# A change to a kernel

A Trainium2 kernel in raw Bass. Each change is traced through the code before it is run; then its result is given, and at the end why.

## The inputs

From the reference program:

~~~python
kernel_name = 'mk_gnn_preln_d4_gnn_r64_3d1b52'
~~~

The reference program's inputs, by name, type and shape:

~~~text
x: float32 [100000, 64]
src: int32 [50000]
dst: int32 [50000]
edge_attr_64: float32 [50000, 64]
L0_gnn_W3: float32 [128, 64]
L0_gnn_b3: float32 [128]
L0_gnn_W4: float32 [64, 128]
L0_gnn_b4: float32 [64]
L1_gnn_W: float32 [64, 64]
L1_gnn_b: float32 [64]
L1_gnn_eps: float32 []
L2_gnn_attn_w: float32 [1, 128]
L2_gnn_temp: float32 [9]
~~~

## The kernel

This version passes the check below. Parts that the changes do not touch are left out, as marked.

~~~python
_N, _E, _D = 100000, 50000, 64
def _build(nc, x, src, dst, edge_attr, W3, b3, W4, b4, W1, b1, eps, attn_w, temp, out):
    import math
    from contextlib import ExitStack
    import concourse.bass as bass
    from concourse import mybir
    f32, f16, i32 = mybir.dt.float32, mybir.dt.float16, mybir.dt.int32
    ALU = mybir.AluOpType
    ACT = mybir.ActivationFunctionType
    AXX = mybir.AxisListType.X
    ds = bass.ds
    P = 128
    N, E, D = _N, _E, _D
    HID = W3.shape[0]
    CH = 14
    NCH = 28
    COLS = CH * NCH
    EP = P * COLS
# ... lines 19 to 21 left out
    FC = COLS
    XC = COLS + 2
    AW = D + 3
    REG = EP + 1
    ZERO = EP
    TILE = P * CH
    NT = -(-N // TILE)
    assert NT % 2 == 0
    LOB = 1024
    NHI = -(-N // LOB)
    PAD = 1 << 20
    BIG = 1 << 22
# ... lines 34 to 37 left out
    K3 = 10
# ... lines 39 to 41 left out
    with ctx:
        def sb(name, shape, dt=f32):
            return ctx.enter_context(nc.sbuf_tensor(name, shape, dt))
        def sem(name):
            return ctx.enter_context(nc.semaphore(name))
        def dram(name, shape, dt=f32):
            return nc.dram_tensor(name, shape, dt, kind="Internal").ap()
        tab_a = dram("tab_a", [N + EP, D])
        tab_b = dram("tab_b", [N + EP, D])
        tab_c = dram("tab_c", [N + EP, D])
        tab_d = dram("tab_d", [N + REG, AW])
        tab_e = dram("tab_e", [N + REG, D])
        alt_d = dram("alt_d", [REG, AW])
# ... lines 55 to 60 stand in the diff
        dstI = sb("dstI", [P, COLS], i32)
        nextI = sb("nextI", [P, COLS], i32)
        prevI = sb("prevI", [P, COLS], i32)
        dst_gat = sb("dst_gat", [P, COLS], i32)
        dst_tab = sb("dst_tab", [P, COLS], i32)
        dst_out = sb("dst_out", [P, COLS], i32)
        idxA = sb("idxA", [P, COLS], i32)
        idxC = sb("idxC", [P, COLS], i32)
        seatI = nextI
        seatf = sb("seatf", [P, COLS])
        place = sb("place", [P, COLS])
# ... lines 72 to 75 left out
        front = sb("front", [P, COLS])
        after = sb("after", [P, COLS])
# ... lines 78 to 84 stand in the diff
        tmpA = sb("tmpA", [P, COLS])
        tmpB = sb("tmpB", [P, COLS])
# ... lines 87 to 89 left out
        fr = sb("fr", [P, 8])
        fidx = sb("fidx", [P, 8], i32)
        F_DST, F_SEAT, F_TAB, F_SEAT_W, F_TAB_W, F_OUT = range(6)
        allcT = sb("allcT", [P, P])
        c0T = sb("c0T", [P, P])
# ... lines 95 to 109 left out
        mixb = sb("mixb", [P, K3 + 1])
        wk = sb("wk", [P, 1])
        lneps = sb("lneps", [P, 1])
        zrow = sb("zrow", [1, AW])
        G = sb("G", [P, 2, CH, AW])
        idxs = sb("idxs", [P, 2, CH], i32)
        vals = sb("vals", [P, 2, CH, 2])
        look = sb("look", [P, 2, CH, 4])
        xin = sb("xin", [P, 2, CH, D])
# ... lines 119 to 124 left out
        U = shared[0:HID, 0:SL].rearrange("p (h q n) -> p h q n", h=2, q=CH // 2)
# ... lines 126 to 129 left out
        agg = sb("agg", [P, CH, D])
# ... lines 131 to 139 left out
        chn = sb("chn", [P, 4, CH])
# ... lines 141 to 144 left out
        FR = sb("FR", [P, 2, AW])
# ... lines 146 to 148 left out
        MF = sb("MF", [P, P + 1])
# ... lines 150 to 155 stand in the diff
        hot_hi = half[:, 3 * LOB:3 * LOB + 2 * P].rearrange("p (a b) -> p a b", a=2)
# ... lines 157 to 163 left out
        HP = ctx.enter_context(nc.psum_tensor("HP", [P, 4, 512], f32))
        TR1 = ctx.enter_context(nc.psum_tensor("TR1", [P, 1024], f32))
        MI = HP[:, 3, :]
        HI = HP[:, 0:2, :]
# ... lines 168 to 173 left out
        dve_step = sem("dve_step")
        pool_step = sem("pool_step")
# ... lines 176 to 179 left out
        look_ready = sem("look_ready")
# ... lines 181 to 186 stand in the diff
        gathered3 = [sem("gathered3_0"), sem("gathered3_1")]
        used = [sem("used0"), sem("used1")]
# ... lines 189 to 191 left out
        raw_stored = [sem("raw_stored0"), sem("raw_stored1")]
# ... lines 193 to 195 left out
        x_loaded = [sem("x_loaded0"), sem("x_loaded1")]
        x_free = [sem("x_free0"), sem("x_free1")]
# ... lines 198 to 214 left out
        f_gathered = sem("f_gathered")
# ... lines 216 to 225 stand in the diff
                self.eng, self.reg = eng, eng.alloc_register(name)
                eng.reg_mov(self.reg, start)
            def more(self, n):
                self.eng.reg_add(self.reg, self.reg, n)
                return self.reg
            def skip(self, n):
                self.eng.reg_add(self.reg, self.reg, n)
        FIRST = 1
        sp_waited, pool_waited, pe_waited = sem("sp_waited"), sem("pool_waited"), sem("pe_waited")
        def cols(t, c, n=CH):
            return t[:, ds(c * n, n)]
        def seats(table, first, c):
            return table[first:first + EP, :].rearrange("(p j) f -> p j f", p=P)[:, ds(c * CH, CH), :]
        def nodes(table, first):
            return table[ds(first, TILE), :].rearrange("(p j) f -> p j f", p=P)
        def wide(t, n=D):
            return t.unsqueeze(2).to_broadcast([t.shape[0], t.shape[1], n])
        def flat_rows(t, R):
# ... lines 244 to 249 stand in the diff
            r_used = [Reached(sp, f"sp_used{s}", FIRST) for s in (0, 1)]
            r_xf = [Reached(sp, f"sp_xf{s}", FIRST) for s in (0, 1)]
# ... lines 252 to 270 left out
            sp.dma_start(prevI[0:1, 1:COLS], dst[0:COLS - 1].unsqueeze(0)).then_inc(loaded, 16)
            sp.dma_start(prevI[1:B, :], dst[COLS - 1:B * COLS - 1].rearrange("(p j) -> p j", j=COLS))\
                .then_inc(loaded, 16)
            sp.dma_start(prevI[B:P, 0:LASTP + 1], dst[B * COLS - 1:E].unsqueeze(0)).then_inc(loaded, 16)
            sp.dma_start(ea_last[0:LASTP, :], edge_attr[B * COLS:E, :]).then_inc(ea_padded, 16)
# ... lines 276 to 281 stand in the diff
                for s in (0, 1):
                    sp.wait_ge(gathered[s], r_gat[s].more(16 * CH))
                    sp.sem_inc(sp_waited, 1)
                    sp.dma_start(X[:, ds((2 * i + s) * CH, CH), :], G[:, s, :, 0:D]).then_inc(x_kept[s], 16)
# ... lines 286 to 297 stand in the diff
                r_xf[s].skip(1)
                sp.dma_start(xin[:, s, :, :], nodes(x, TILES[NT - 2 + s])).then_inc(x_loaded[s], 16)
            for s in (0, 1):
                sp.wait_ge(x_free[s], r_xf[s].reg)
# ... lines 302 to 307 stand in the diff
                if k == "c":
                    sp.wait_ge(ea_padded, 32)
                sp.wait_ge(stored[k], r_st[k].more(16 * NCH))
                sp.sem_inc(sp_waited, 1)
                sp.wait_ge(f_stored, r_fs.more(16))
                sp.sem_inc(sp_waited, 1)
                with sp.Fori(0, NCH // 2) as i:
                    for s in (0, 1):
# ... lines 316 to 320 left out
                        if k == "c":
# ... lines 322 to 324 left out
                            sp.dma_start(ea[112:B, s, :, :], ev[112:B, ds(c * CH, CH), :])\
                                .then_inc(ea_loaded[s], 16)
# ... lines 327 to 332 stand in the diff
            r_used = [Reached(pool, f"pool_used{s}", FIRST) for s in (0, 1)]
            r_xk = [Reached(pool, f"pool_xk{s}", FIRST) for s in (0, 1)]
            r_raw = [Reached(pool, f"pool_raw{s}", FIRST) for s in (0, 1)]
            r_sc = [Reached(pool, f"pool_sc{s}") for s in (0, 1)]
            r_lk = [Reached(pool, f"pool_lk{s}") for s in (0, 1)]
            r_fg = Reached(pool, "pool_fg")
            r_fr = Reached(pool, "pool_fr")
# ... lines 340 to 344 left out
            def last_row(table):
                pool.reg_add(bound, zero, table.shape[0] - 1)
            def gather(to, table, index, s):
                pool.indirect_dma_start(to, None, table, bass.IndirectOffsetOnAxis(ap=index, axis=0),
                                        bounds_check=bound, oob_is_err=False).then_inc(s, 16)
            def scatter(table, index, frm, s):
                pool.indirect_dma_start(table, bass.IndirectOffsetOnAxis(ap=index, axis=0), frm, None,
                                        bounds_check=bound, oob_is_err=False).then_inc(s, 16)
# ... lines 353 to 402 left out
            with pool.Fori(0, NCH // 2) as i:
                for s in (0, 1):
# ... lines 405 to 408 left out
                    for j in range(CH):
                        gather(look[:, s, j, :], lookup, idxs[:, s, j:j + 1], looked[s])
                for s in (0, 1):
                    c = 2 * i + s
# ... lines 413 to 423 stand in the diff
                        pool.wait_ge(used[s], r_used[s].reg)
                        pool.sem_inc(pool_waited, 1)
                        r_used[s].skip(1)
                        pool.wait_ge(raw_stored[s], r_raw[s].reg)
                        pool.sem_inc(pool_waited, 1)
# ... lines 429 to 435 left out
            def front_sums(table, col, W):
                for s in (0, 1):
                    pool.wait_ge(raw_stored[s], r_raw[s].reg)
                    pool.sem_inc(pool_waited, 1)
                last_row(table)
                gather(FR[:, 0, 0:W], table, fidx[:, col:col + 1], f_gathered)
            def front_rows(table, col, frm):
                pool.wait_ge(f_ready, r_fr.more(1))
                pool.sem_inc(pool_waited, 1)
                last_row(table)
                scatter(table, fidx[:, col:col + 1], frm, f_stored)
                pool.wait_ge(f_stored, r_fs.more(16))
                pool.sem_inc(pool_waited, 1)
# ... lines 449 to 495 left out
            pool.wait_ge(stored["e"], r_stored["e"].more(16 * NCH))
            pool.sem_inc(pool_waited, 1)
            pool.wait_ge(dense_stored["e"][0], FIRST + 16 * NT // 2)
            pool.wait_ge(dense_stored["e"][1], FIRST + 16 * NT // 2)
# ... lines 500 to 514 stand in the diff
            last_row(out)
            with pool.Fori(0, NCH // 2) as i:
                for s in (0, 1):
                    pool.wait_ge(final_ready[s], r_fin[s].more(1))
                    pool.sem_inc(pool_waited, 1)
# ... lines 520 to 526 left out
                    for j in range(CH):
                        scatter(out, idxs[:, s, j:j + 1], G[:, s, j, 0:D], scattered[s])
            scatter(out, fidx[:, F_OUT:F_OUT + 1], X[:, FC, :], final_stored)
            for s in (0, 1):
# ... lines 531 to 536 stand in the diff
            r_var = Reached(act, "act_var")
            r_rows = Reached(act, "act_rows")
            r_raw = Reached(act, "act_raw")
# ... lines 540 to 570 left out
            def store_raw(to, s, W):
                act.wait_ge(raw_ready, r_raw.more(1))
                act.dma_start(to, G[:, s, :, 0:W]).then_inc(raw_stored[s], 16)
# ... lines 574 to 675 left out
            with act.Fori(0, K2 // 2):
                for table, first in ((alt_d, 0), (tab_d, N)):
# ... lines 678 to 684 left out
                    nc.scalar.activation(fm[:, 6:8], fm[:, 4:6], ACT.Exp).then_inc(exp_ready, 1)
            with act.Fori(0, NCH) as c:
# ... lines 687 to 697 stand in the diff
            r_mix = Reached(pe, "pe_mix")
# ... lines 699 to 736 left out
            def turn_one(to, frm, n):
                pe.wait_ge(to_turn, r_turn.more(1))
                pe.sem_inc(pe_waited, 1)
                nc.tensor.transpose(to, frm, ident[0:n, 0:n]).then_inc(turned, 1)
# ... lines 741 to 765 left out
            def dense_products(s):
                pe.wait_ge(rows_ready, r_rows.more(1))
                pe.sem_inc(pe_waited, 1)
                hidden(row_ac[s], CH, TR_OF[s])
            def dense_linear(s):
                pe.wait_ge(rows_ready, r_rows.more(1))
                pe.sem_inc(pe_waited, 1)
                linear(row_ac[s], CH, TR_OF[s], w1Te)
            dense_products(0)
            dense_linear(0)
            dense_products(1)
            r_rows.skip(1)
            dense_linear(1)
            with pe.Fori(0, NT // 2 - 1):
                dense_products(0)
                r_rows.skip(2)
                dense_linear(0)
                dense_products(1)
                r_rows.skip(2)
                dense_linear(1)
            def carry_turns(W):
                turn_one(MI[0:W, 0:P], carry[:, 0:W], P)
                turn_one(MI[:, 128:128 + W], IT[0:W, :], W)
            with pe.Fori(0, NCH):
# ... lines 790 to 809 left out
            with pe.Fori(0, K2):
                turn_one(MI[0:AW, 0:P], mrep[:, :], P)
                turn_one(MI[0:AW, 0:P], carry[:, :], P)
# ... lines 813 to 819 stand in the diff
            v = nc.vector
            r_sd = Reached(dve, "dve_sd")
# ... lines 822 to 834 left out
            def nth():
                steps[0] += 1
                return steps[0]
            def fresh():
                dve.sem_clear(dve_step)
                steps[0] = 0
# ... lines 841 to 845 left out
            v.memset(dstI[:, :], PAD)
            v.memset(nextI[:, :], PAD)
# ... lines 848 to 853 stand in the diff
            dve.wait_ge(dve_step, nth())
            dve.sem_inc(zeros_ready, 1)
            for k, w in enumerate(mix):
# ... lines 857 to 862 stand in the diff
            v.memset(dnorm[:, :], 0.0)
            v.memset(fm[:, :], 0.0)
# ... lines 865 to 891 left out
            def at_front(to, arr):
                v.tensor_tensor(tmpA[:, :], front[:, :], arr, ALU.mult).then_inc(dve_step, 1)
                dve.wait_ge(dve_step, nth())
                v.tensor_reduce(to, tmpA[:, :], AXX, ALU.add).then_inc(dve_step, 1)
                dve.wait_ge(dve_step, nth())
# ... lines 897 to 930 left out
            def to_pe():
                dve.sem_inc(to_turn, 1)
                dve.wait_ge(turned, r_turned.more(1))
# ... lines 934 to 1034 left out
            def xcols(c):
                return X[:, ds(c * CH, CH), :]
# ... lines 1037 to 1069 left out
            def dense_a(s):
                dve.wait_ge(x_loaded[s], r_xl[s].more(16))
                dve.wait_ge(dense_stored["c"][s], r_dc[s].reg)
                r_dc[s].skip(16)
                norm(xin[:, s, :, :], row_ac[s][:, :, :], CH)
                dve.sem_inc(rows_ready, 1)
# ... lines 1076 to 1086 left out
            def dense_d(s):
                xs = xin[:, s, :, :]
                after_linear(xs, CH, TR_OF[s])
                dve.wait_ge(dense_stored["d"][s], r_dd[s].reg)
                r_dd[s].skip(16)
                norm(xs, row_d[s][:, :, 0:D], CH)
                v.scalar_tensor_tensor(xs, row_d[s][:, :, 0:D], tempb[:, 0:1], xs, ALU.mult, ALU.add).then_inc(dve_step, 1)
                dve.wait_ge(dve_step, nth())
# ... lines 1095 to 1104 left out
            def dense_dots(s):
                dots(row_d[s][:, :, :], CH)
                dve.sem_inc(rows_ready, 1)
# ... lines 1108 to 1135 left out
            dense_c(0)
            dense_a(1)
# ... lines 1138 to 1157 stand in the diff
            dve.wait_ge(dve_step, nth())
            v.tensor_tensor(seatf[:, :], seatf[:, :], tmpA[:, :], ALU.mult).then_inc(dve_step, 1)
            dve.wait_ge(dve_step, nth())
            v.tensor_scalar(seatf[:, :], seatf[:, :], float(ZERO), None, ALU.add).then_inc(dve_step, 1)
# ... lines 1162 to 1164 left out
            def begin():
                v.memset(carry[:, :], 0.0).then_inc(dve_step, 1)
                dve.wait_ge(dve_step, nth())
# ... lines 1168 to 1310 left out
            def seats_only():
                v.tensor_scalar(idxC[:, :], seatf[:, :], float(N), None, ALU.add).then_inc(dve_step, 1)
                dve.wait_ge(dve_step, nth())
                dve.sem_inc(step_done, 1)
# ... lines 1315 to 1445 left out
            dve.wait_ge(stored["e"], r_stored["e"].reg)
            stage_e(X[:, FC:XC, :], 2, f_ready)
            dve.wait_ge(f_stored, r_fs.more(16))
# ... lines 1449 to 1456 stand in the diff
                dve.wait_ge(dve_step, nth())
                begin()
                with dve.Fori(0, NCH // 2) as i:
                    fresh()
                    for s in (0, 1):
# ... lines 1462 to 1473 left out
                        v.tensor_tensor(agg[:, :, :], g, wide(chn[:, 3, :]), ALU.mult).then_inc(dve_step, 1)
                        dve.wait_ge(dve_step, nth())
# ... lines 1476 to 1485 stand in the diff
                dve.wait_ge(dve_step, nth())
                v.scalar_tensor_tensor(X[:, FC, :], FR[:, 0, 0:D], fm[:, 4:5], X[:, FC, :],
# ... lines 1488 to 1500 stand in the diff
                    dve.wait_ge(scattered[s], r_sc[s].reg)
                    r_sc[s].skip(16 * CH)
# ... lines 1503 to 1508 stand in the diff
    import numpy as np
# ... lines 1510 to 1524 left out
~~~

## The check

Each version is built for the chip and then run in the instruction-level simulator with its race detector on. The run must end, and the outputs must be finite and agree with the reference within bounds. A version can fail by a data race, a semaphore race, a deadlock, NaN or inf, wrong values, a read of memory that it has not written, or a refusal by the build. The simulator fills memory that was never written with NaN and refuses most reads of bytes that still belong to an earlier tile.

## Change 1, to the kernel above

~~~diff
--- before.py
+++ after.py
@@ -55,6 +55,10 @@
         alt_e = dram("alt_e", [REG, D])
         raw = dram("raw", [EP, D])
         lookup = dram("lookup", [NHI * LOB, 4])
+        short = dram("short", [EP, 2])
+        kept = dram("kept", [7, P, COLS])
+        KEPT = K_CONT, K_FRONT, K_OUT, K_FACTOR, K_DNORM, K_SEAT, K_SHORT = range(7)
+        counts = dram("counts", [P, 1])
         ea_last = dram("ea_last", [COLS, D])
         X = sb("X", [P, XC, D])
         srcI = sb("srcI", [P, COLS], i32)
@@ -78,7 +82,6 @@
         dinv = sb("dinv", [P, XC])
         dnorm = sb("dnorm", [P, XC])
         snE = sb("snE", [P, COLS])
-        dnE = sb("dnE", [P, COLS])
         s2V = dst_gat.bitcast(f32)
         s2E = dst_tab.bitcast(f32)
         mx = prevI.bitcast(f32)
@@ -150,6 +153,21 @@
         mrep = sb("mrep", [P, AW])
         row = sb("row", [1, 2, P + 1])
         fm = sb("fm", [P, 8])
+        sl = sb("sl", [P, 10])
+        S_N, S_LAST, S_C0, S_ALLC, S_ON, S_NEXT, S_PREV, S_M, S_NOTON, S_DN = range(10)
+        fidx2 = sb("fidx2", [P, 3], i32)
+        shortI = sb("shortI", [1, 1], i32)
+        zeros = sb("zeros", [P, D])
+        rec = G[:, 1, :, :].rearrange("p a b -> p (a b)")[:, 0:2 * COLS].rearrange("p (a b) -> p a b", b=2)
+        to_short = dst_gat
+        map_at = dst_gat
+        dst2 = dst_tab.bitcast(f32)[:, :]
+        src2I, dst2I = prevI, idxC
+        scrA, scrB = seatf, nextI.bitcast(f32)[:, :]
+        cont2 = srcI.bitcast(f32)[:, :]
+        row2 = nextI.bitcast(f32)[:, :]
+        dn2, sn2 = seatf, tmpB
+        seat2, dnd2 = dst_gat.bitcast(f32)[:, :], dst_tab.bitcast(f32)[:, :]
         half = xin[:, :, :, :].rearrange("p s j f -> p (s j f)").bitcast(f16)
         iota16 = half[:, 0:LOB]
         hot_lo = half[:, LOB:3 * LOB].rearrange("p (a b) -> p a b", a=2)
@@ -181,6 +199,7 @@
         look_stored = sem("look_stored")
         count_ready = sem("count_ready")
         scattered = [sem("scattered0"), sem("scattered1")]
+        mapped = [sem("mapped0"), sem("mapped1")]
         looked = [sem("looked0"), sem("looked1")]
         look_done = sem("look_done")
         gathered = [sem("gathered0"), sem("gathered1")]
@@ -216,10 +235,25 @@
         f_rows = sem("f_rows")
         f_ready = sem("f_ready")
         f_stored = sem("f_stored")
+        short_to = sem("short_to")
+        counts_stored = sem("counts_stored")
+        short_zero = sem("short_zero")
+        short_done = sem("short_done")
+        short_loaded = sem("short_loaded")
+        ends_ready = sem("ends_ready")
+        ends_moved = sem("ends_moved")
+        kept_ready = sem("kept_ready")
+        kept_stored = sem("kept_stored")
+        map_ready = sem("map_ready")
+        src2_ready = sem("src2_ready")
+        looked_up = sem("looked_up")
+        arrays_free = sem("arrays_free")
+        kept_loaded = sem("kept_loaded")
         step_done = sem("step_done")
         final_ready = [sem("final_ready0"), sem("final_ready1")]
         final_stored = sem("final_stored")
         zeros_ready = sem("zeros_ready")
+        short_zeros = sem("short_zeros")
         zeros_stored = sem("zeros_stored")
         class Reached:
             def __init__(self, eng, name, start=0):
@@ -244,6 +278,7 @@
             return t.unsqueeze(1).to_broadcast([P, R, t.shape[1]])
         TILES = [t * TILE for t in range(NT - 1)] + [N - TILE]
         TR_OF = [TR, TR1]
+        PAIR1, PAIR2 = NT // 6, NT // 4 + 1
         block = ctx.enter_context(nc.Block())
         @block.sync
         def _(sp):
@@ -276,6 +311,9 @@
             sp.wait_ge(zeros_ready, 1)
             sp.dma_start(ea_last[LASTP:COLS, :].rearrange("(o a) d -> o a d", o=1),
                          zrow[:, 0:D].unsqueeze(1).to_broadcast([1, COLS - LASTP, D])).then_inc(ea_padded, 16)
+            sp.dma_start(short.rearrange("(p j) f -> p j f", p=P).rearrange("p j f -> p (j f)")
+                         .rearrange("p (a b) -> p a b", b=16),
+                         zeros[:, 0:16].unsqueeze(1).to_broadcast([P, COLS // 8, 16])).then_inc(short_zero, 16)
             for t, z in ((tab_d, N + ZERO), (alt_d, ZERO), (tab_e, N + ZERO), (alt_e, ZERO)):
                 sp.dma_start(t[z:z + 1, :], zrow[:, 0:t.shape[1]]).then_inc(zeros_stored, 16)
             with sp.Fori(0, NCH // 2) as i:
@@ -286,12 +324,30 @@
             sp.wait_ge(look_ready, 1)
             sp.dma_start(lookup.rearrange("(p j) f -> p j f", p=NHI), lookI[0:NHI, :, :])\
                 .then_inc(look_stored, 16)
-            with sp.Fori(0, NT // 2 - 1) as i:
-                for s in (0, 1):
-                    sp.wait_ge(x_free[s], r_xf[s].reg)
-                    sp.sem_inc(sp_waited, 1)
-                    r_xf[s].skip(1)
-                    sp.dma_start(xin[:, s, :, :], nodes(x, (2 * i + s) * TILE)).then_inc(x_loaded[s], 16)
+            def keep(k, t):
+                sp.dma_start(kept[k], t[:, :]).then_inc(kept_stored, 16)
+            def load_tiles(first, last):
+                with sp.Fori(first, last) as i:
+                    for s in (0, 1):
+                        sp.wait_ge(x_free[s], r_xf[s].reg)
+                        sp.sem_inc(sp_waited, 1)
+                        r_xf[s].skip(1)
+                        sp.dma_start(xin[:, s, :, :], nodes(x, (2 * i + s) * TILE)).then_inc(x_loaded[s], 16)
+            load_tiles(0, PAIR2 + 1)
+            sp.wait_ge(short_to, 1)
+            sp.dma_start(counts, sl[:, S_N:S_N + 1]).then_inc(counts_stored, 16)
+            sp.wait_ge(counts_stored, 16)
+            sp.dma_start(row[:, 1, 0:P], counts.rearrange("p o -> o p")).then_inc(short_loaded, 16)
+            sp.wait_ge(short_done, 1)
+            sp.dma_start(rec, short.rearrange("(p j) f -> p j f", p=P)).then_inc(short_loaded, 16)
+            sp.wait_ge(ends_ready, 1)
+            sp.dma_start(sl[0:P - 1, S_NEXT:S_NEXT + 1], dst2[1:P, 0:1]).then_inc(ends_moved, 16)
+            sp.dma_start(sl[1:P, S_PREV:S_PREV + 1], sl[0:P - 1, S_LAST:S_LAST + 1]).then_inc(ends_moved, 16)
+            sp.wait_ge(kept_ready, 1)
+            keep(K_CONT, cont2)
+            keep(K_FRONT, tmpB[:, :])
+            keep(K_OUT, scrB)
+            load_tiles(PAIR2 + 1, NT // 2 - 1)
             for s in (0, 1):
                 sp.wait_ge(x_free[s], r_xf[s].reg)
                 sp.sem_inc(sp_waited, 1)
@@ -302,6 +358,11 @@
                 sp.sem_inc(sp_waited, 1)
                 sp.wait_ge(out_stored[s], FIRST + 16 * NT // 2)
                 sp.sem_inc(sp_waited, 1)
+            sp.wait_ge(kept_ready, 2)
+            keep(K_FACTOR, dn2[:, :])
+            keep(K_DNORM, dnd2)
+            keep(K_SEAT, row2)
+            keep(K_SHORT, seat2)
             r_fs = Reached(sp, "sp_fs")
             r_st = {k: Reached(sp, f"sp_stored_{k}", FIRST) for k in "abc"}
             for k, t in (("a", tab_a), ("b", tab_b), ("c", tab_c)):
@@ -327,6 +388,12 @@
                             sp.dma_start(ea[B:P, s, :, :],
                                          ea_last[ds(c * CH, CH), :].rearrange("(o a) d -> o a d", o=1))\
                                 .then_inc(ea_loaded[s], 16)
+            sp.wait_ge(arrays_free, 1)
+            sp.wait_ge(kept_stored, 16 * len(KEPT))
+            for k, t in ((K_CONT, after[:, :]), (K_FRONT, front[:, :]), (K_OUT, idxA.bitcast(f32)),
+                         (K_FACTOR, mx), (K_DNORM, seatf[:, :]), (K_SEAT, idxC.bitcast(f32)),
+                         (K_SHORT, seatI.bitcast(f32))):
+                sp.dma_start(t[:, :], kept[k]).then_inc(kept_loaded, 16)
         @block.gpsimd
         def _(pool):
             r_step = Reached(pool, "pool_steps")
@@ -413,11 +480,68 @@
                     pool.wait_ge(looked[s], r_lk[s].more(16 * CH))
                     pool.sem_inc(pool_waited, 1)
                     pool.tensor_copy(cols(idxA, c), look[:, s, :, 0])
-                    pool.tensor_copy(cols(dnE, c), look[:, s, :, 1])
                     pool.tensor_copy(cols(snE, c), look[:, s, :, 2]).then_inc(pool_step, 1)
                     pool.wait_ge(pool_step, r_step.more(1))
                     pool.sem_inc(pool_waited, 1)
             pool.sem_inc(look_done, 1)
+            pool.wait_ge(short_to, 1)
+            pool.wait_ge(short_zero, 16)
+            last_row(short)
+            with pool.Fori(0, NCH // 2) as i:
+                for s in (0, 1):
+                    pool.tensor_copy(idxs[:, s, :], cols(to_short, 2 * i + s))
+                    pool.tensor_copy(vals[:, s, :, 0], cols(srcI, 2 * i + s))
+                    pool.tensor_copy(vals[:, s, :, 1], cols(dstI, 2 * i + s)).then_inc(pool_step, 1)
+                    pool.wait_ge(pool_step, r_step.more(1))
+                    pool.sem_inc(pool_waited, 1)
+                    last_row(short)
+                    for j in range(CH):
+                        scatter(short, idxs[:, s, j:j + 1], vals[:, s, j, :], scattered[s])
+                for s in (0, 1):
+                    pool.wait_ge(scattered[s], r_sc[s].more(16 * CH))
+                    pool.sem_inc(pool_waited, 1)
+            pool.sem_inc(short_done, 1)
+            r_map = [Reached(pool, f"pool_map{s}") for s in (0, 1)]
+            ones = lookup.rearrange("n (a f) -> (n a) f", f=1)
+            pool.wait_ge(map_ready, 1)
+            last_row(ones)
+            short_cols = pool.value_load(shortI[0:1, 0:1], min_val=0, max_val=COLS)
+            with pool.Fori(0, NCH // 2) as i:
+                with pool.If(i * (2 * CH) < short_cols):
+                    for s in (0, 1):
+                        pool.tensor_copy(idxs[:, s, :], cols(map_at, 2 * i + s))
+                        pool.tensor_copy(vals[:, s, :, 0], cols(scrA, 2 * i + s)).then_inc(pool_step, 1)
+                        pool.wait_ge(pool_step, r_step.more(1))
+                        pool.sem_inc(pool_waited, 1)
+                        last_row(ones)
+                        for j in range(CH):
+                            scatter(ones, idxs[:, s, j:j + 1], vals[:, s, j, 0:1], mapped[s])
+                    for s in (0, 1):
+                        pool.wait_ge(mapped[s], r_map[s].more(16 * CH))
+                        pool.sem_inc(pool_waited, 1)
+            def look_up(index, parts):
+                with pool.Fori(0, NCH // 2) as i:
+                    with pool.If(i * (2 * CH) < short_cols):
+                        for s in (0, 1):
+                            pool.tensor_copy(idxs[:, s, :], cols(index, 2 * i + s)).then_inc(pool_step, 1)
+                            pool.wait_ge(pool_step, r_step.more(1))
+                            pool.sem_inc(pool_waited, 1)
+                            last_row(lookup)
+                            for j in range(CH):
+                                gather(look[:, s, j, :], lookup, idxs[:, s, j:j + 1], looked[s])
+                        for s in (0, 1):
+                            c = 2 * i + s
+                            pool.wait_ge(looked[s], r_lk[s].more(16 * CH))
+                            pool.sem_inc(pool_waited, 1)
+                            for k, to in parts:
+                                last = pool.tensor_copy(cols(to, c), look[:, s, :, k])
+                            last.then_inc(pool_step, 1)
+                            pool.wait_ge(pool_step, r_step.more(1))
+                            pool.sem_inc(pool_waited, 1)
+            look_up(dst2I, [(1, dnd2)])
+            pool.wait_ge(kept_stored, 48)
+            look_up(src2I, [(0, row2), (1, dn2), (2, sn2), (3, seat2)])
+            pool.sem_inc(looked_up, 1)
             def sweep(table, idx, W, done=gathered):
                 with pool.Fori(0, NCH // 2) as i:
                     for s in (0, 1):
@@ -500,15 +624,9 @@
             pool.sem_inc(pool_waited, 1)
             pool.wait_ge(step_done, r_sd.more(1))
             pool.sem_inc(pool_waited, 1)
-            with pool.Fori(0, K3 // 2):
-                sweep(tab_e, idxC, D, gathered3)
-                pool.wait_ge(step_done, r_sd.more(1))
-                pool.sem_inc(pool_waited, 1)
-                front_sums(alt_e, F_SEAT, D)
-                front_rows(alt_e, F_SEAT_W, FR[:, 0, 0:D])
-                sweep(alt_e, seatI, D, gathered3)
-                front_sums(tab_e, F_TAB, D)
-                front_rows(tab_e, F_TAB_W, FR[:, 0, 0:D])
+            sweep(tab_e, idxC, D, gathered3)
+            front_sums(alt_e, F_SEAT, D)
+            front_rows(alt_e, F_SEAT_W, FR[:, 0, 0:D])
             for s in (0, 1):
                 pool.wait_ge(out_stored[s], FIRST + 16 * NT // 2)
             r_fin = [Reached(pool, f"pool_fin{s}") for s in (0, 1)]
@@ -531,6 +649,67 @@
                 pool.wait_ge(scattered[s], r_sc[s].reg)
                 pool.sem_inc(pool_waited, 1)
             pool.wait_ge(final_stored, 16)
+            pool.wait_ge(kept_loaded, 16 * len(KEPT))
+            def short_sweep(table, idx):
+                with pool.Fori(0, NCH // 2) as i:
+                    with pool.If(i * (2 * CH) < short_cols):
+                        for s in (0, 1):
+                            pool.wait_ge(used[s], r_used[s].reg)
+                            pool.sem_inc(pool_waited, 1)
+                            r_used[s].skip(1)
+                            if table is not out:
+                                pool.wait_ge(raw_stored[s], r_raw[s].reg)
+                                pool.sem_inc(pool_waited, 1)
+                                r_raw[s].skip(16)
+                            pool.tensor_copy(idxs[:, s, :], cols(idx, 2 * i + s)).then_inc(pool_step, 1)
+                            pool.wait_ge(pool_step, r_step.more(1))
+                            pool.sem_inc(pool_waited, 1)
+                            last_row(table)
+                            for j in range(CH):
+                                gather(G[:, s, j, 0:D], table, idxs[:, s, j:j + 1], gathered3[s])
+            def short_front(table):
+                for s in (0, 1):
+                    pool.wait_ge(raw_stored[s], r_raw[s].reg)
+                    pool.sem_inc(pool_waited, 1)
+                last_row(table)
+                gather(FR[:, 0, 0:D], table, fidx2[:, 0:1], f_gathered)
+                pool.wait_ge(f_ready, r_fr.more(1))
+                pool.sem_inc(pool_waited, 1)
+                last_row(table)
+                scatter(table, fidx2[:, 1:2], FR[:, 0, 0:D], f_stored)
+                pool.wait_ge(f_stored, r_fs.more(16))
+                pool.sem_inc(pool_waited, 1)
+            last_row(out)
+            gather(X[:, FC, :], out, fidx2[:, 2:3], f_gathered)
+            short_sweep(out, idxA)
+            pool.wait_ge(short_zeros, 32)
+            short_sweep(alt_e, idxC)
+            short_front(tab_b)
+            with pool.Fori(0, (K3 - 2) // 2):
+                short_sweep(tab_b, seatI)
+                short_front(tab_c)
+                short_sweep(tab_c, seatI)
+                short_front(tab_b)
+            last_row(out)
+            with pool.Fori(0, NCH // 2) as i:
+                with pool.If(i * (2 * CH) < short_cols):
+                    for s in (0, 1):
+                        pool.wait_ge(final_ready[s], r_fin[s].more(1))
+                        pool.sem_inc(pool_waited, 1)
+                        pool.wait_ge(scattered[s], r_sc[s].reg)
+                        pool.sem_inc(pool_waited, 1)
+                        r_sc[s].skip(16 * CH)
+                        pool.tensor_copy(idxs[:, s, :], cols(idxA, 2 * i + s)).then_inc(pool_step, 1)
+                        pool.wait_ge(pool_step, r_step.more(1))
+                        pool.sem_inc(pool_waited, 1)
+                        last_row(out)
+                        for j in range(CH):
+                            scatter(out, idxs[:, s, j:j + 1], G[:, s, j, 0:D], scattered[s])
+            scatter(out, fidx2[:, 2:3], X[:, FC, :], final_stored)
+            for s in (0, 1):
+                pool.wait_ge(scattered[s], r_sc[s].reg)
+                pool.sem_inc(pool_waited, 1)
+            pool.wait_ge(final_stored, 32)
             pool.wait_ge(look_stored, 16)
         @block.scalar
         def _(act):
@@ -687,11 +866,21 @@
                 root(CH)
                 store_rows(seats(tab_e, N, c), rowsE[:, :, :], stored["e"])
             root(2)
-            with act.Fori(0, K3 // 2):
-                for table, first in ((alt_e, 0), (tab_e, N)):
-                    with act.Fori(0, NCH // 2) as i:
+            with act.Fori(0, NCH // 2) as i:
+                for s in (0, 1):
+                    store_raw(seats(alt_e, 0, 2 * i + s), s, D)
+            act.dma_start(tab_b[ZERO:ZERO + 1, :], zrow[:, 0:D]).then_inc(short_zeros, 16)
+            act.dma_start(tab_c[ZERO:ZERO + 1, :], zrow[:, 0:D]).then_inc(short_zeros, 16)
+            short_cols = act.value_load(shortI[0:1, 0:1], min_val=0, max_val=COLS)
+            def short_stores(table):
+                with act.Fori(0, NCH // 2) as i:
+                    with act.If(i * (2 * CH) < short_cols):
                         for s in (0, 1):
-                            store_raw(seats(table, first, 2 * i + s), s, D)
+                            store_raw(seats(table, 0, 2 * i + s), s, D)
+            short_stores(tab_b)
+            with act.Fori(0, (K3 - 2) // 2):
+                short_stores(tab_c)
+                short_stores(tab_b)
         @block.tensor
         def _(pe):
             r_rows = Reached(pe, "pe_rows")
@@ -813,7 +1002,10 @@
                 turn_one(MI[:, 128:128 + AW], IT[0:AW, :], AW)
                 turn_one(MI[:, 256:256 + AW], TF[0:AW, 0:P], AW)
                 spread_turns()
-            with pe.Fori(0, K3):
+            carry_turns(D)
+            turn_one(MI[:, 0:P], allcT[:, :], P)
+            turn_one(MI[:, 0:P], allcT[:, :], P)
+            with pe.Fori(0, K3 - 1):
                 carry_turns(D)
         @block.vector
         def _(dve):
@@ -848,6 +1040,7 @@
             v.memset(prevI[:, :], PAD).then_inc(dve_step, 1)
             dve.wait_ge(dve_step, nth())
             dve.sem_inc(cleared, 1)
+            v.memset(zeros[:, :], 0.0)
             v.memset(zrow[:, :], 0.0).then_inc(dve_step, 1)
             dve.wait_ge(dve_step, nth())
             v.memset(zrow[:, AW - 1:AW], 1.0).then_inc(dve_step, 1)
@@ -857,6 +1050,7 @@
                 v.memset(mixb[:, k:k + 1], w)
             v.memset(lneps[:, :], LN_EPS)
             v.memset(rowsD[:, :, AW - 1:AW], 1.0)
+            v.memset(sl[:, :], -1.0)
             v.memset(FR[:, :, :], 0.0)
             v.memset(X[:, FC + 1:XC, :], 0.0)
             v.memset(dinv[:, :], 0.0)
@@ -1138,20 +1332,138 @@
             dense_d(0)
             dense_e(0)
             dense_c(1)
-            with dve.Fori(0, NT // 2 - 1):
-                fresh()
-                for s in (0, 1):
-                    dense_a(s)
-                    dense_dots(s)
-                    dense_d(1 - s)
-                    dense_e(1 - s)
-                    dense_c(s)
+            def dense_pairs(n):
+                with dve.Fori(0, n):
+                    fresh()
+                    for s in (0, 1):
+                        dense_a(s)
+                        dense_dots(s)
+                        dense_d(1 - s)
+                        dense_e(1 - s)
+                        dense_c(s)
+            dense_pairs(PAIR1)
+            dve.wait_ge(look_done, 1)
+            cn, dl = sl[:, S_N:S_N + 1], sl[:, S_LAST:S_LAST + 1]
+            v.tensor_scalar(tmpA[:, :], idxA[:, :], float(N), None, ALU.is_ge)
+            v.tensor_scalar(tmpB[:, :], dstI[:, :], float(N), None, ALU.is_lt)
+            v.tensor_scalar(fm[:, 0:1], place[:, 0:1], float(-N - 1), None, ALU.add)
+            v.tensor_copy(dl, dstI[:, COLS - 1:COLS]).then_inc(dve_step, 1)
+            dve.wait_ge(dve_step, nth())
+            v.tensor_tensor(tmpA[:, :], tmpA[:, :], tmpB[:, :], ALU.mult).then_inc(dve_step, 1)
+            dve.wait_ge(dve_step, nth())
+            v.tensor_tensor_scan(tmpB[:, :], tmpA[:, :], tmpA[:, :], 0.0, ALU.add, ALU.max).then_inc(dve_step, 1)
+            dve.wait_ge(dve_step, nth())
+            v.tensor_copy(cn, tmpB[:, COLS - 1:COLS]).then_inc(dve_step, 1)
+            dve.wait_ge(dve_step, nth())
+            v.scalar_tensor_tensor(tmpB[:, :], tmpB[:, :], fm[:, 0:1], tmpA[:, :], ALU.add, ALU.mult).then_inc(dve_step, 1)
+            dve.wait_ge(dve_step, nth())
+            v.tensor_scalar(tmpA[:, :], tmpA[:, :], float(-BIG), float(BIG), ALU.mult, ALU.add).then_inc(dve_step, 1)
+            dve.wait_ge(dve_step, nth())
+            v.tensor_tensor(to_short[:, :], tmpA[:, :], tmpB[:, :], ALU.add).then_inc(dve_step, 1)
+            dve.wait_ge(dve_step, nth())
+            dve.sem_inc(short_to, 1)
+            dense_pairs(PAIR2 - PAIR1)
+            dve.wait_ge(short_loaded, 32)
+            v.tensor_reduce(row[:, 0, 0:1], row[:, 1, 0:P], AXX, ALU.max).then_inc(dve_step, 1)
+            dve.wait_ge(dve_step, nth())
+            v.tensor_scalar(row[:, 0, 0:1], row[:, 0, 0:1], 1.0, float(COLS), ALU.add, ALU.min).then_inc(dve_step, 1)
+            dve.wait_ge(dve_step, nth())
+            v.tensor_copy(shortI[:, :], row[:, 0, 0:1])
+            def live_columns():
+                v.tensor_scalar(tmpA[:, :], place[:, :], place[:, 0:1], None, ALU.subtract).then_inc(dve_step, 1)
+                dve.wait_ge(dve_step, nth())
+                v.tensor_scalar(tmpB[:, :], tmpA[:, :], cn, None, ALU.is_lt).then_inc(dve_step, 1)
+                dve.wait_ge(dve_step, nth())
+            live_columns()
+            v.tensor_copy(src2I[:, :], rec[:, :, 0])
+            v.scalar_tensor_tensor(dst2, rec[:, :, 1], dl, tmpB[:, :], ALU.subtract, ALU.mult).then_inc(dve_step, 1)
+            dve.wait_ge(dve_step, nth())
+            v.tensor_scalar(dst2, dst2, dl, None, ALU.add).then_inc(dve_step, 1)
+            dve.wait_ge(dve_step, nth())
+            dve.sem_inc(ends_ready, 1)
+            v.tensor_scalar(dst2I[:, :], dst2, float(N - 1), None, ALU.min)
+            v.memset(cont2[:, 0:1], 0.0)
+            v.tensor_tensor(cont2[:, 1:COLS], dst2[:, 1:COLS], dst2[:, 0:COLS - 1], ALU.is_equal).then_inc(dve_step, 1)
+            dve.wait_ge(dve_step, nth())
+            v.tensor_scalar(sl[:, S_M:S_M + 1], cn, float(COLS - 1), None, ALU.min)
+            v.tensor_reduce(sl[:, S_ALLC:S_ALLC + 1], cont2[:, 1:COLS], AXX, ALU.min)
+            dve.wait_ge(ends_moved, 32)
+            v.tensor_tensor(sl[:, S_ON:S_ON + 1], dl, sl[:, S_NEXT:S_NEXT + 1], ALU.is_equal)
+            v.tensor_tensor(sl[:, S_C0:S_C0 + 1], dst2[:, 0:1], sl[:, S_PREV:S_PREV + 1], ALU.is_equal).then_inc(dve_step, 1)
+            dve.wait_ge(dve_step, nth())
+            v.tensor_tensor(sl[:, S_ALLC:S_ALLC + 1], sl[:, S_ALLC:S_ALLC + 1], sl[:, S_C0:S_C0 + 1], ALU.mult)
+            v.tensor_scalar(sl[:, S_NOTON:S_NOTON + 1], sl[:, S_ON:S_ON + 1], -1.0, 1.0, ALU.mult, ALU.add)
+            v.tensor_copy(scrA[:, COLS - 1:COLS], sl[:, S_ON:S_ON + 1])
+            v.tensor_copy(scrA[:, 0:COLS - 1], cont2[:, 1:COLS]).then_inc(dve_step, 1)
+            dve.wait_ge(dve_step, nth())
+            v.tensor_scalar(scrA[:, :], scrA[:, :], -1.0, 1.0, ALU.mult, ALU.add)
+            v.tensor_scalar(tmpA[:, :], tmpA[:, :], sl[:, S_M:S_M + 1], sl[:, S_NOTON:S_NOTON + 1],
+                            ALU.is_equal, ALU.mult).then_inc(dve_step, 1)
+            dve.wait_ge(dve_step, nth())
+            v.tensor_tensor(scrA[:, :], scrA[:, :], tmpB[:, :], ALU.mult).then_inc(dve_step, 1)
+            dve.wait_ge(dve_step, nth())
+            v.tensor_tensor(scrA[:, :], scrA[:, :], tmpA[:, :], ALU.max).then_inc(dve_step, 1)
+            dve.wait_ge(dve_step, nth())
+            v.tensor_scalar(scrB, scrA[:, :], -1.0, 1.0, ALU.mult, ALU.add)
+            v.memset(tmpB[:, :], 0.0).then_inc(dve_step, 1)
+            dve.wait_ge(dve_step, nth())
+            v.tensor_tensor_scan(tmpA[:, :], scrB, tmpB[:, :], 1.0, ALU.mult, ALU.add).then_inc(dve_step, 1)
+            dve.wait_ge(dve_step, nth())
+            v.tensor_scalar(tmpB[:, 0:1], tmpA[:, 0:1], -1.0, 1.0, ALU.mult, ALU.add)
+            v.tensor_tensor(tmpB[:, 1:COLS], tmpA[:, 0:COLS - 1], tmpA[:, 1:COLS], ALU.subtract).then_inc(dve_step, 1)
+            dve.wait_ge(dve_step, nth())
+            v.tensor_scalar(tmpB[:, :], tmpB[:, :], sl[:, S_C0:S_C0 + 1], None, ALU.mult).then_inc(dve_step, 1)
+            dve.wait_ge(dve_step, nth())
+            v.tensor_reduce(fr[:, 0:1], tmpB[:, :], AXX, ALU.add)
+            v.tensor_tensor(tmpA[:, :], tmpB[:, :], place[:, :], ALU.mult).then_inc(dve_step, 1)
+            dve.wait_ge(dve_step, nth())
+            v.tensor_reduce(fr[:, 1:2], tmpA[:, :], AXX, ALU.add).then_inc(dve_step, 1)
+            dve.wait_ge(dve_step, nth())
+            v.tensor_tensor(tmpA[:, :], tmpB[:, :], dst2, ALU.mult).then_inc(dve_step, 1)
+            dve.wait_ge(dve_step, nth())
+            v.tensor_reduce(fr[:, 2:3], tmpA[:, :], AXX, ALU.add)
+            v.tensor_scalar(fr[:, 3:4], fr[:, 0:1], -1.0, 1.0, ALU.mult, ALU.add).then_inc(dve_step, 1)
+            dve.wait_ge(dve_step, nth())
+            v.scalar_tensor_tensor(fr[:, 4:5], fr[:, 3:4], place[:, 0:1], fr[:, 1:2], ALU.mult, ALU.add)
+            v.scalar_tensor_tensor(fidx2[:, 2:3], fr[:, 3:4], float(BIG), fr[:, 2:3], ALU.mult, ALU.add).then_inc(dve_step, 1)
+            dve.wait_ge(dve_step, nth())
+            v.tensor_scalar(fr[:, 5:6], fr[:, 4:5], float(-N), None, ALU.add).then_inc(dve_step, 1)
+            dve.wait_ge(dve_step, nth())
+            v.tensor_copy(fidx2[:, 0:1], fr[:, 5:6])
+            v.scalar_tensor_tensor(fidx2[:, 1:2], fr[:, 3:4], float(BIG), fr[:, 5:6], ALU.mult, ALU.add).then_inc(dve_step, 1)
+            dve.wait_ge(dve_step, nth())
+            v.tensor_scalar(scrB, scrA[:, :], float(-BIG), float(BIG), ALU.mult, ALU.add).then_inc(dve_step, 1)
+            dve.wait_ge(dve_step, nth())
+            v.scalar_tensor_tensor(tmpA[:, :], dst2, 4.0, scrB, ALU.mult, ALU.add)
+            v.scalar_tensor_tensor(scrB, tmpB[:, :], float(BIG), scrB, ALU.mult, ALU.add).then_inc(dve_step, 1)
+            dve.wait_ge(dve_step, nth())
+            v.tensor_scalar(map_at[:, :], tmpA[:, :], 3.0, None, ALU.add)
+            v.tensor_scalar(scrA[:, :], place[:, :], float(-N - ZERO), None, ALU.add)
+            v.tensor_tensor(nextI[:, :], dst2, scrB, ALU.add).then_inc(dve_step, 1)
+            dve.wait_ge(dve_step, nth())
+            dve.sem_inc(kept_ready, 1)
+            dve.sem_inc(map_ready, 1)
+            dense_pairs(NT // 2 - 1 - PAIR2)
             dense_dots(0)
             dense_d(1)
             dense_e(1)
             dense_dots(1)
             dve.wait_ge(f_stored, r_fs.more(16))
-            dve.wait_ge(look_done, 1)
+            dve.wait_ge(looked_up, 1)
+            v.tensor_tensor(dn2[:, :], dn2[:, :], sn2[:, :], ALU.mult).then_inc(dve_step, 1)
+            dve.wait_ge(dve_step, nth())
+            live_columns()
+            v.tensor_scalar(row2, row2, float(-N - ZERO), None, ALU.add)
+            v.tensor_tensor(dn2[:, :], dn2[:, :], tmpB[:, :], ALU.mult)
+            v.tensor_tensor(seat2, seat2, tmpB[:, :], ALU.mult).then_inc(dve_step, 1)
+            dve.wait_ge(dve_step, nth())
+            v.tensor_tensor(row2, row2, tmpB[:, :], ALU.mult)
+            v.tensor_scalar(map_at[:, :], seat2, float(ZERO), None, ALU.add).then_inc(dve_step, 1)
+            dve.wait_ge(dve_step, nth())
+            v.tensor_scalar(nextI[:, :], row2, float(ZERO), None, ALU.add).then_inc(dve_step, 1)
+            dve.wait_ge(dve_step, nth())
+            dve.sem_inc(kept_ready, 1)
+            dve.wait_ge(kept_stored, 16 * len(KEPT))
             v.tensor_scalar(tmpA[:, :], idxA[:, :], float(N), None, ALU.is_ge).then_inc(dve_step, 1)
             dve.wait_ge(dve_step, nth())
             v.tensor_scalar(seatf[:, :], idxA[:, :], float(-N - ZERO), None, ALU.add).then_inc(dve_step, 1)
@@ -1449,8 +1761,6 @@
             v.tensor_copy(mx[:, :], snE[:, :])
             v.tensor_copy(idxC[:, :], idxA[:, :]).then_inc(dve_step, 1)
             dve.wait_ge(dve_step, nth())
-            v.tensor_tensor(snE[:, :], snE[:, :], dnE[:, :], ALU.mult).then_inc(dve_step, 1)
-            dve.wait_ge(dve_step, nth())
             dve.sem_inc(step_done, 1)
             def step_e(k, first):
                 v.tensor_copy(wk[:, :], mixb[:, ds(k + 1, 1)]).then_inc(dve_step, 1)
@@ -1476,10 +1786,6 @@
                         dve.sem_inc(used[s], 1)
                         v.tensor_tensor(xcols(c), xcols(c), agg[:, :, :], ALU.add).then_inc(dve_step, 1)
                         dve.wait_ge(dve_step, nth())
-                if first:
-                    seats_only()
-                v.tensor_copy(mx[:, :], snE[:, :]).then_inc(dve_step, 1)
-                dve.wait_ge(dve_step, nth())
                 carry_in(D)
                 dve.sem_inc(f_ready, 1)
                 v.tensor_tensor(fm[:, 4:5], dnorm[:, FC:FC + 1], wk[:, :], ALU.mult).then_inc(dve_step, 1)
@@ -1488,13 +1794,11 @@
                                        ALU.mult, ALU.add).then_inc(dve_step, 1)
                 dve.wait_ge(dve_step, nth())
                 dve.wait_ge(f_stored, r_fs.more(16))
-            with dve.Fori(0, K3 // 2) as i:
-                fresh()
-                step_e(2 * i, True)
-                step_e(2 * i + 1, False)
+            step_e(0, True)
+            dve.sem_inc(arrays_free, 1)
             r_sc = [Reached(dve, f"dve_sc{s}") for s in (0, 1)]
             for s in (0, 1):
-                r_sc[s].skip(16 * CH * (NCH // 2))
+                r_sc[s].skip(2 * 16 * CH * (NCH // 2))
             with dve.Fori(0, NCH // 2) as i:
                 fresh()
                 for s in (0, 1):
@@ -1503,6 +1807,74 @@
                     v.tensor_copy(G[:, s, :, 0:D], xcols(2 * i + s)).then_inc(dve_step, 1)
                     dve.wait_ge(dve_step, nth())
                     dve.sem_inc(final_ready[s], 1)
+            fresh()
+            v.tensor_copy(allcT[:, :], sl[:, S_C0:S_C0 + 1].to_broadcast([P, P])).then_inc(dve_step, 1)
+            dve.wait_ge(dve_step, nth())
+            to_pe()
+            v.tensor_copy(c0T[:, :], MI[:, 0:P])
+            v.tensor_copy(allcT[:, :], sl[:, S_ALLC:S_ALLC + 1].to_broadcast([P, P])).then_inc(dve_step, 1)
+            dve.wait_ge(dve_step, nth())
+            to_pe()
+            v.tensor_copy(allcT[:, :], MI[:, 0:P])
+            dve.wait_ge(kept_loaded, 16 * len(KEPT))
+            dve.wait_ge(f_gathered, r_fg.more(16))
+            at_front(sl[:, S_DN:S_DN + 1], seatf[:, :])
+            short_cols = dve.value_load(shortI[0:1, 0:1], min_val=0, max_val=COLS)
+            with dve.Fori(0, NCH // 2) as i:
+                with dve.If(i * (2 * CH) < short_cols):
+                    fresh()
+                    for s in (0, 1):
+                        dve.wait_ge(gathered3[s], r_gat3[s].more(16 * CH))
+                        v.tensor_copy(xcols(2 * i + s), G[:, s, :, 0:D]).then_inc(dve_step, 1)
+                        dve.wait_ge(dve_step, nth())
+                        dve.sem_inc(used[s], 1)
+            fresh()
+            def short_step(k):
+                v.tensor_copy(wk[:, :], mixb[:, ds(k, 1)]).then_inc(dve_step, 1)
+                dve.wait_ge(dve_step, nth())
+                begin()
+                with dve.Fori(0, NCH // 2) as i:
+                    with dve.If(i * (2 * CH) < short_cols):
+                        fresh()
+                        for s in (0, 1):
+                            c = 2 * i + s
+                            g = G[:, s, :, 0:D]
+                            v.tensor_copy(chn[:, 0, :], cols(after, c))
+                            v.tensor_copy(chn[:, 1, :], cols(mx, c))
+                            v.tensor_copy(chn[:, 2, :], cols(seatf, c)).then_inc(dve_step, 1)
+                            dve.wait_ge(dve_step, nth())
+                            v.tensor_scalar(chn[:, 3, :], chn[:, 2, :], wk[:, 0:1], None, ALU.mult).then_inc(dve_step, 1)
+                            dve.wait_ge(dve_step, nth())
+                            dve.wait_ge(gathered3[s], r_gat3[s].more(16 * CH))
+                            v.tensor_tensor(g, g, wide(chn[:, 1, :]), ALU.mult).then_inc(dve_step, 1)
+                            dve.wait_ge(dve_step, nth())
+                            chain(s, D, chn[:, 0, :])
+                            v.tensor_tensor(agg[:, :, :], g, wide(chn[:, 3, :]), ALU.mult).then_inc(dve_step, 1)
+                            dve.wait_ge(dve_step, nth())
+                            dve.sem_inc(used[s], 1)
+                            v.tensor_tensor(xcols(c), xcols(c), agg[:, :, :], ALU.add).then_inc(dve_step, 1)
+                            dve.wait_ge(dve_step, nth())
+                fresh()
+                carry_in(D)
+                dve.sem_inc(f_ready, 1)
+                v.tensor_tensor(fm[:, 4:5], sl[:, S_DN:S_DN + 1], wk[:, :], ALU.mult).then_inc(dve_step, 1)
+                dve.wait_ge(dve_step, nth())
+                v.scalar_tensor_tensor(X[:, FC, :], FR[:, 0, 0:D], fm[:, 4:5], X[:, FC, :],
+                                       ALU.mult, ALU.add).then_inc(dve_step, 1)
+                dve.wait_ge(dve_step, nth())
+                dve.wait_ge(f_stored, r_fs.more(16))
+            with dve.Fori(2, K3 + 1) as k:
+                fresh()
+                short_step(k)
+            with dve.Fori(0, NCH // 2) as i:
+                with dve.If(i * (2 * CH) < short_cols):
+                    fresh()
+                    for s in (0, 1):
+                        dve.wait_ge(scattered[s], r_sc[s].reg)
+                        r_sc[s].skip(16 * CH)
+                        v.tensor_copy(G[:, s, :, 0:D], xcols(2 * i + s)).then_inc(dve_step, 1)
+                        dve.wait_ge(dve_step, nth())
+                        dve.sem_inc(final_ready[s], 1)
 _ARGS = ["x", "src", "dst", "edge_attr_64", "L0_gnn_W3", "L0_gnn_b3", "L0_gnn_W4", "L0_gnn_b4",
          "L1_gnn_W", "L1_gnn_b", "L1_gnn_eps", "L2_gnn_attn_w", "L2_gnn_temp"]
 def kernel(**inputs):
~~~

### Trace

1. Hunks in order.
- DRAM: `short`, `kept`, `counts`. `dnE` is dropped.
- SBUF: `sl`, `fidx2`, `shortI`, `zeros`, plus aliases on `G[:,1]`, `dst_gat`, `dst_tab`, `prevI`, `idxC`, `seatf`, `nextI`, `srcI`, `tmpB`.
- Semaphores: `mapped`, the `short_*`, `kept_*`, `ends_*` names and others.
- SP: zeroes `short`, splits the tile loads, moves counts, records and ends, and saves and reloads seven arrays.
- Pool: compacts short edges, scatters seats into `lookup`, does two look-ups, one full step, nine short steps and a second output scatter.
- ACT: one full store pass and nine short ones.
- PE: one carry, two turns, nine carries.
- DVE: split dense loop, index building, one `step_e`, short steps.

2. Space and shapes. `dnE` frees 392*4 = 1568 bytes per partition. The new tiles take 40+12+4+256 bytes, so SBUF shrinks. `rec` needs 784 floats, and `G[:,1]` has 14*67 = 938. The zeroing of `short` uses 49 groups of 16, which is 784. `zeros` is set before the `zrow` memset whose `dve_step` is waited on, ahead of `zeros_ready`.

3. Does the split loading deadlock? NT = 56, so PAIR1 = 9, PAIR2 = 15, and there are 27 pairs. SP runs `load_tiles(0, 16)`, tile pairs 0 to 15. DVE's prologue uses pair 0, and loop trip m uses pair m+1. The first 15 trips therefore end at pair 15, which is loaded. `short_to` comes after 9 trips; SP reaches its wait later and finds it already set. Loading pair 15 slot 1 needs pair 14's slot freed by `dense_e(1)` in trip 14, and that trip runs before `dve.wait_ge(short_loaded, 32)`. SP then loads `row` and `rec`, so 32 arrives. It resumes at pair 16 after `kept_ready`, which DVE sends before its last 12 trips. No cycle.

4. Compaction. `place[:,0] - N - 1` plus the inclusive count gives the packed position. Unselected edges get BIG = 4194304, out of bounds for EP = 50176. All such sums stay below 2^24, the bound the Trainium skill gives for exact integers in VectorE's fp32. Pool waits `short_zero` and `short_to`, waits each trip's scatters before refilling `idxs` and `vals`, then increments `short_done`. SP reads `short` only after that.

5. Could `rec` overwrite G while an early `x_kept` DMA still reads it? The waits on the last `x_kept` are in lines left out, so this is not decided by the printed code. The sweep's later writes to G are ordered: Pool waits `map_ready`, which DVE sends after reading `rec`.

6. Alias lifetimes. `cont2` overwrites `srcI` after Pool's copies, ordered through `short_done` and `short_loaded`. `tmpB`, `nextI` and `srcI` are saved by SP after `kept_ready` 1. Pool overwrites `nextI` and `tmpB` only in the second `look_up`, after `pool.wait_ge(kept_stored, 48)`. The first look-up overwrites `dst2` with `dnd2`, but DVE has already waited `ends_moved` 32 and finished with `dst2`. Can the later four saves satisfy 48 early? They need `kept_ready` 2, which needs `looked_up`, which follows that wait. Closed. DVE waits 112 before reusing `seatf`. Whether unseen code still needs the old `dst_gat` or `dst_tab` cannot be read.

7. Untouched columns past the short count. `seat2` and `row2` there hold old integer bits read as floats: tiny and finite. `live_columns` makes a zero mask, and `ZERO` is added. No NaN follows. Dead columns in executed chunks have factor 0 and gather the zero row.

8. Ends and fronts. Dead columns take destination `dl`, so a run may carry through them to the next partition. The end column for that run is `min(cn, COLS-1)` when `S_NOTON`, always below max count + 1. `S_PREV` and `S_NEXT` at the edges keep -1. The running product finds the first end, and `S_C0` selects it as front. `K_OUT` masks it by BIG, while `fidx2[:,2:3]` handles it. A destination of PAD gives an out-of-bounds index. The map writes element `4*dst+3` of `lookup`, under 401408.

9. Step counts. `step_e(0)` uses `mixb` column 1; the short loop runs k = 2 to 10, nine steps. Pool does `alt_e`, then four pairs `tab_b`, `tab_c`: nine sweeps. ACT stores to `tab_b`, then `tab_c`, `tab_b` four times: nine. PE has nine final carries and two turns for the two `to_pe` calls. Each Pool front scatter meets one DVE `f_ready` and `f_stored` wait. Equal.

10. Does the odd `out` sweep break the slot counters? It increments `used` through DVE and skips `raw_stored` in Pool; DVE calls no `chain`, and ACT stores nothing. Counters agree. G is safe because Pool has waited the output scatters and `final_stored` 16. The `alt_e` gather waits `raw_stored`, and `front_sums` already waited the complete set. Both zero rows of `tab_b` and `tab_c` are waited through `short_zeros` 32; `zrow[:,0:D]` excludes the 1.0 at column 66.

11. `scattered`: one added full pass is 14*224 = 3136, so DVE's new baseline of 6272 fits. After the main output loop it stands at 9408, where the second output loop starts on Pool and DVE alike. Each DVE write to G thus waits the earlier scatters, and Pool waits `final_ready`.

12. Conditionals. All three engines use the same `shortI` and condition, so trips agree. The Pool load follows `map_ready`, ACT's follows `raw_ready` waits, and DVE's follows its own steps. In DVE, `fresh()` begins each conditional body and also follows the loop, so a skipped body leaves no wrong static count. ACT's conditional stores advance its register only when DVE sends `raw_ready`.

13. Reloading. `arrays_free` follows `step_e(0)`, whose gathers and front scatter are complete. SP then overwrites `after`, `front`, `idxA`, `mx`, `seatf`, `idxC` and `seatI`. DVE's output loop reads only X and writes G. Pool and DVE wait `kept_loaded` 112 before use. Pool's old output loop reads its indices in lines left out; the printed `dst_out` array is the natural source. The two transposed turns wait `turned`, and the copy back into `allcT` is followed by waited steps before the carry uses it.

14. Arithmetic. Step 0 keeps `mx = snE`; later factors were `snE*dnE`, now `dn2*sn2` from look-up columns 1 and 2. `K_SEAT` gives row - N, matching the removed shift into `alt_e`. Sources with no short end read ZERO, which is right since their deeper sums vanish.

15. Weighing. No printed line shows a fault. The riskiest new access is Pool's second look-up over saved arrays, closed by `pool.wait_ge(kept_stored, 48)`. The residue is the hidden `x_kept` ordering before `rec`, hidden alias uses and register totals. The forecast is a pass.

Verdict before the run: it passes the check (chance of passing: 72 in 100).

### Result

The version passed the check.

## Why change 1 passed

A near version deadlocked:

~~~text
DeadlockException: Deadlock detected!
simulate(): machine quiescent with 12 timeline(s) still parked — deadlock:
  Core 0: DVE waits for PE, PE waits for ACT, ACT waits for DVE.
  The program has branches, so an instruction said to be still to come may never run.
  Core 0: DVE is stuck at I-4777 (TensorReduce, kernel.py:1357): turned (Sem171) is 5 and must be >= 6. PE I-3376 (Matmult, kernel.py:923) would add 1, but comes 19 instructions after I-3356, where PE is stuck; 20 more instructions would add to it.
[cut]
~~~

From that version to this one (the hunks that bear on the fault; 7 others are left out):

~~~diff
--- before.py
+++ after.py
@@ -59,4 +59,5 @@
         kept = dram("kept", [7, P, COLS])
         KEPT = K_CONT, K_FRONT, K_OUT, K_FACTOR, K_DNORM, K_SEAT, K_SHORT = range(7)
+        counts = dram("counts", [P, 1])
         ea_last = dram("ea_last", [COLS, D])
         X = sb("X", [P, XC, D])
@@ -235,4 +237,5 @@
         f_stored = sem("f_stored")
         short_to = sem("short_to")
+        counts_stored = sem("counts_stored")
         short_zero = sem("short_zero")
         short_done = sem("short_done")
@@ -333,4 +335,8 @@
                         sp.dma_start(xin[:, s, :, :], nodes(x, (2 * i + s) * TILE)).then_inc(x_loaded[s], 16)
             load_tiles(0, PAIR2 + 1)
+            sp.wait_ge(short_to, 1)
+            sp.dma_start(counts, sl[:, S_N:S_N + 1]).then_inc(counts_stored, 16)
+            sp.wait_ge(counts_stored, 16)
+            sp.dma_start(row[:, 1, 0:P], counts.rearrange("p o -> o p")).then_inc(short_loaded, 16)
             sp.wait_ge(short_done, 1)
             sp.dma_start(rec, short.rearrange("(p j) f -> p j f", p=P)).then_inc(short_loaded, 16)
@@ -960,15 +966,11 @@
             r_rows.skip(1)
             dense_linear(1)
-            def dense_pairs(n):
-                with pe.Fori(0, n):
-                    dense_products(0)
-                    r_rows.skip(2)
-                    dense_linear(0)
-                    dense_products(1)
-                    r_rows.skip(2)
-                    dense_linear(1)
-            dense_pairs(PAIR1)
-            turn_one(MI[0:1, 0:P], sl[:, S_N:S_N + 1], P)
-            dense_pairs(NT // 2 - 1 - PAIR1)
+            with pe.Fori(0, NT // 2 - 1):
+                dense_products(0)
+                r_rows.skip(2)
+                dense_linear(0)
+                dense_products(1)
+                r_rows.skip(2)
+                dense_linear(1)
             def carry_turns(W):
                 turn_one(MI[0:W, 0:P], carry[:, 0:W], P)
@@ -1354,17 +1356,18 @@
             v.tensor_copy(cn, tmpB[:, COLS - 1:COLS]).then_inc(dve_step, 1)
             dve.wait_ge(dve_step, nth())
-            to_pe()
-            v.tensor_reduce(row[:, 0, 0:1], MI[0:1, 0:P], AXX, ALU.max)
             v.scalar_tensor_tensor(tmpB[:, :], tmpB[:, :], fm[:, 0:1], tmpA[:, :], ALU.add, ALU.mult).then_inc(dve_step, 1)
             dve.wait_ge(dve_step, nth())
-            v.tensor_scalar(row[:, 0, 0:1], row[:, 0, 0:1], 1.0, float(COLS), ALU.add, ALU.min)
             v.tensor_scalar(tmpA[:, :], tmpA[:, :], float(-BIG), float(BIG), ALU.mult, ALU.add).then_inc(dve_step, 1)
             dve.wait_ge(dve_step, nth())
-            v.tensor_copy(shortI[:, :], row[:, 0, 0:1])
             v.tensor_tensor(to_short[:, :], tmpA[:, :], tmpB[:, :], ALU.add).then_inc(dve_step, 1)
             dve.wait_ge(dve_step, nth())
             dve.sem_inc(short_to, 1)
             dense_pairs(PAIR2 - PAIR1)
-            dve.wait_ge(short_loaded, 16)
+            dve.wait_ge(short_loaded, 32)
+            v.tensor_reduce(row[:, 0, 0:1], row[:, 1, 0:P], AXX, ALU.max).then_inc(dve_step, 1)
+            dve.wait_ge(dve_step, nth())
+            v.tensor_scalar(row[:, 0, 0:1], row[:, 0, 0:1], 1.0, float(COLS), ALU.add, ALU.min).then_inc(dve_step, 1)
+            dve.wait_ge(dve_step, nth())
+            v.tensor_copy(shortI[:, :], row[:, 0, 0:1])
             def live_columns():
                 v.tensor_scalar(tmpA[:, :], place[:, :], place[:, 0:1], None, ALU.subtract).then_inc(dve_step, 1)
~~~

The fragile place is the largest short count, which must cross partitions in the middle of the software-pipelined dense loop. This version sends it by DMA: SP waits `short_to`, stores `sl[:, S_N:S_N + 1]` to `counts`, waits `counts_stored` for 16, and reloads it as `row[:, 1, 0:P]`. DVE goes on with 6 more pairs and only then waits `dve.wait_ge(short_loaded, 32)`, which covers both the row and `rec`. PE keeps one unbroken `with pe.Fori(0, NT // 2 - 1):`.

The near version put `turn_one(MI[0:1, 0:P], sl[:, S_N:S_N + 1], P)` between two PE loops and called `to_pe()` in DVE after 9 trips. DVE then stood at the TensorReduce I-4777 with `turned` 5 of 6. The Matmult I-3376 that would add 1 lay 19 instructions behind I-3356, where PE waited for ACT and ACT for DVE. PE executes in program order, so it had to finish its dense work first, and that work needed a DVE step placed after `to_pe()`. Which ACT wait closed the ring is likely a dense one; its lines are left out.

The rule comes from the code and the message: a blocking round trip inside a skewed pipeline must not need work that the blocked engine still owes.

On a chip. No chip run of this version is shown, and a pass in the simulator leaves that open.

The trace in hindsight. The forecast was right. Step 3 decided it: with NT = 56 the 16 loaded pairs cover DVE's 15 trips, and `short_to` after 9 trips lets SP, once Pool has sent `short_done`, supply both 16s of `short_loaded`. It did not ask why the count travels through DRAM, or note that PE's loop stays whole, which is what the near run shows to matter. Step 11's recount holds, 3136, 6272 and 9408, because the conditional seat scatters use `mapped`; the step does not say so.

Three details are wrong, though none bears on the verdict. Step 3's 27 counts the loop trips; 56 tiles make 28 pairs. Step 12 says `fresh()` follows the conditional loop, but none follows the last one, and no DVE step comes after it. Step 14 speaks of a removed shift into `alt_e`, but the removed `seats_only()` adds N, which is the index for `tab_e`; row - N is right because the rows of `alt_e` start at 0. Steps 5 and 6 left `x_kept` ordering and old alias uses to left-out lines, and step 13 guessed `dst_out`; the pass settles these doubts for this simulator run.

To carry over. When a cross-engine round trip is put inside a software-pipelined loop, check that the other engine can reach its half without work the waiting engine does only afterwards; here moving the value by DMA and waiting later avoided the cycle.
